# A change to a kernel

A Trainium2 kernel in raw Bass. Each change is traced through the code before it is run; then its result is given, and at the end why.

## The inputs

From the reference program:

~~~python
kernel_name = 'mk_vit_tower_d1_tok_img256_r4_248e32'
~~~

The reference program's inputs, by name, type and shape:

~~~text
x: float32 [32, 64, 64, 64]
L0_tok_ln_q_w: float32 [64]
L0_tok_ln_q_b: float32 [64]
L0_tok_Wq: float32 [64, 64]
L0_tok_ln_kv_w: float32 [64]
L0_tok_ln_kv_b: float32 [64]
L0_tok_Wkv: float32 [128, 64]
L0_tok_proj_w: float32 [64, 64]
L0_tok_proj_b: float32 [64]
L0_attn_Wx: float32 [64, 128]
L0_attn_bx: float32 [128]
L0_attn_Wbc: float32 [64, 256]
L0_attn_bbc: float32 [256]
L0_attn_Wd: float32 [64, 128]
L0_attn_bd: float32 [128]
L0_attn_Wy: float32 [128, 64]
L0_attn_by: float32 [64]
L0_ffn_w1s: float32 [255, 64]
L0_ffn_b1s: float32 [255]
L0_ffn_w2s: float32 [255, 64, 64]
L0_ffn_b2s: float32 [255, 64]
~~~

## The kernel

This version passes the check below. Parts that the changes do not touch are left out, as marked.

~~~python
import numpy as np
import concourse.bass as bass
from concourse import mybir
from contextlib import ExitStack
F32 = mybir.dt.float32
F32R = mybir.dt.float32r
ALU = mybir.AluOpType
ACT = mybir.ActivationFunctionType
AX = mybir.AxisListType
P = 128
B, C, HW = 32, 64, 64
S = 4
TH = HW // S
TOK = TH * TH
# ... lines 15 to 18 left out
TILES = B // 2
CH = 512
NCH = PIX // CH
ORDER = [0, 4, 2, 6, 1, 5, 3, 7]
EPS = 1e-5
def tokenizer(nc, ctx, A, h1, avg, cen):
    def sb(name, shape, dt=F32):
        return ctx.enter_context(nc.sbuf_tensor(name, shape, dt))
    def bank(name):
        return ctx.enter_context(nc.psum_tensor(name, [P, CH], F32))
    def sem(name):
        return ctx.enter_context(nc.semaphore(name))
# ... lines 31 to 60 left out
    sel = sb("sel", [P, 2, 32])
# ... lines 62 to 69 left out
    x_in = [sem(f"x_in{i}") for i in range(NX)]
    LOADS, CENTRED, MASKS = 16 * 6, 8, 32
    with ExitStack() as wctx:
        wsem = lambda n: wctx.enter_context(nc.semaphore(n))
        zeroed, loaded, masks, scaled, prod, folded = (wsem(n) for n in
            ("w_zeroed", "w_loaded", "w_masks", "w_scaled", "w_prod", "w_folded"))
        with nc.Block() as block:
            @block.sync
            def _(sp):
                for b in range(2):
                    sp.dma_start(vec[C * b:C * b + C, 0:5], A["tok_vectors"]).then_inc(loaded, 16)
                sp.dma_start(x[:, 0, :], x_v[0, :, :]).then_inc(x_in[0], 16)
                sp.wait_ge(zeroed, 2)
                for b in range(2):
# ... lines 84 to 86 left out
                    sp.dma_start(w_ld[s, :, s], w).then_inc(loaded, 16)
                    sp.dma_start(w_out[o, s], w[:, 3, :]).then_inc(loaded, 16)
                for t in range(1, NX):
                    sp.dma_start(x[:, t, :], x_v[t, :, :]).then_inc(x_in[t], 16)
                sp.wait_ge(loaded, LOADS)
            @block.gpsimd
            def _(pool):
                g = nc.gpsimd
                n = [0]
                def step(ins):
                    ins.then_inc(masks, 1)
                    n[0] += 1
                    pool.wait_ge(masks, n[0])
                def band(view, fill_outside, lo_base, lo_pat, lo_mul, hi_base, hi_pat, hi_mul):
                    step(g.affine_select(out=view, in_=view, compare_op=ALU.is_ge, fill=fill_outside, base=lo_base,
                                         pattern=lo_pat, channel_multiplier=lo_mul))
                    step(g.affine_select(out=view, in_=view, compare_op=ALU.is_ge, fill=fill_outside, base=hi_base,
                                         pattern=hi_pat, channel_multiplier=hi_mul))
# ... lines 105 to 109 left out
                step(g.affine_select(out=cen[:, :], in_=cen[:, :], compare_op=ALU.not_equal, fill=1.0, base=0,
                                     pattern=[[-1, P]], channel_multiplier=1))
# ... lines 112 to 127 left out
            def _(v):
                nc.vector.memset(w_ld[:, :, :], 0.0).then_inc(zeroed, 1)
                nc.vector.memset(w_out[:, :], 0.0).then_inc(zeroed, 1)
                v.wait_ge(loaded, LOADS)
                v.wait_ge(masks, CENTRED)
                for i, w in ((0, 0), (1, 2), (2, 2)):
                    nc.vector.tensor_scalar(w_sc[:, i, :], w_ld[:, i, :], vec[:, w:w + 1], None, ALU.mult).then_inc(scaled, 1)
                nc.vector.tensor_scalar(avg_px[:, :], avg[:, :], 1.0 / NP, None, ALU.mult).then_inc(folded, 1)
# ... lines 136 to 138 left out
                nc.vector.tensor_scalar(gq[:, :], b_k[0][:, 0:P], C ** -0.5 / NP, None, ALU.mult).then_inc(folded, 1)
                nc.vector.tensor_scalar(vec[:, 5:6], b_k[1][:, 0:1], C ** -0.5, None, ALU.mult).then_inc(folded, 1)
# ... lines 141 to 148 left out
            def _(pe):
                pe.wait_ge(scaled, 3)
# ... lines 151 to 162 left out
    done = {n: sem(n) for n in names.split()}
# ... lines 164 to 170 left out
    def _(sp):
        for t in range(NX, TILES):
            sp.wait_ge(done["kv_product"], NCH * (t - NX + 1))
            sp.wait_ge(done["moments"], t - NX + 1)
            sp.wait_ge(done["squared"], 4 * (t - NX + 1))
            sp.wait_ge(done["px_halved"], 2 * (t - NX + 1))
            sp.dma_start(x[:, t % NX, :], x_v[t, :, :]).then_inc(x_in[t % NX], 16)
    @block.scalar
    def _(act):
# ... lines 180 to 189 left out
        def pool_square(t):
# ... lines 191 to 195 left out
            a.activation(rs2[:, TOK:2 * TOK], rs2[:, 0:TOK], ACT.Square, scale=NP ** -0.5).then_inc(done["pooled_squared"], 1)
        def pool_bias(t):
# ... lines 198 to 200 left out
            a.activation(h1[:, TOK * t:TOK * t + TOK], rs2[:, 0:TOK], ACT.Identity, scale=1.0 / NP, bias=vec[:, 7:8]).then_inc(done["pooled_biased"], 1)
# ... lines 202 to 213 left out
        def q_rstd(t):
# ... lines 215 to 217 left out
            a.activation(rq[:, :], rq[:, :], ACT.Exp, scale=-0.5).then_inc(done["q_rstd"], 1)
# ... lines 219 to 244 left out
        def kv_rstd(t):
# ... lines 246 to 248 left out
            a.activation(rkv[:, :], rkv[:, :], ACT.Exp, scale=-0.5).then_inc(done["kv_rstd"], 1)
        def copy_v(t, n):
# ... lines 251 to 255 left out
            a.activation(v_sb[:, t % 2, n, :], b_v[n % 2][:, :], ACT.Copy).then_inc(done["v_copied"], 1)
# ... lines 257 to 352 left out
    def _(v):
# ... lines 354 to 365 left out
        def qk_mul(t, n):
# ... lines 367 to 374 left out
            d.tensor_tensor(qk[:, slot(n), :].rearrange("p (h s w) -> p h s w", s=S, w=HW),
                            b_k[n % 2][:, :].rearrange("p (h s w) -> p h s w", s=S, w=HW),
                            q4[:, t % 2, 2 * j:2 * j + 2, :].rearrange("p h (o w) -> p h o w", o=1).broadcast_to([P, 2, S, HW]),
                            ALU.mult).then_inc(done["qk_ready"], 1)
        def va_mul(t, n):
# ... lines 380 to 386 left out
            d.tensor_tensor(va[:, slot(n), :], b_a[n % 2][:, :], v_sb[:, t % 2, n, :], ALU.mult).then_inc(done["va_ready"], 1)
        def kv_var(t):
# ... lines 389 to 394 left out
            d.tensor_tensor(rkv[:, :], b_x[:, :], msq[:, :], ALU.subtract).then_inc(done["kv_var"], 1)
        hs = lambda a, h: a[:, 256 * h:256 * h + 256].rearrange("p (s w u) -> p s w u", s=S, u=S)
        hb = lambda a, h: a[:, TH * h:TH * h + TH].rearrange("p (a w u) -> p a w u", a=1, u=1).broadcast_to([P, S, TH, S])
        def scale_scores(t):
# ... lines 399 to 402 left out
            d.tensor_tensor(b_s[:, :], b_s[:, :], rkv[:, :], ALU.mult).then_inc(done["scores_scaled"], 1)
# ... lines 404 to 409 left out
        def shift_scores(t):
# ... lines 411 to 413 left out
            for h in range(2):
                d.tensor_tensor(hs(b_s, h), hs(b_s, h), hb(mx, h), ALU.subtract).then_inc(done["scores_shifted"], 1)
# ... lines 416 to 421 left out
        def scale_exps(t):
# ... lines 423 to 425 left out
            d.tensor_tensor(b_s[:, :], b_s[:, :], rkv[:, :], ALU.mult).then_inc(done["exps_scaled"], 1)
# ... lines 427 to 431 left out
        def weigh(t):
            if not live(t):
                return
            v.wait_ge(done["exps_scaled"], t + 1)
            v.wait_ge(done["exp_recip"], t + 1)
            if t > 0:
                v.wait_ge(done["a_spread"], 4 * t)
            for h in range(2):
                d.tensor_tensor(hs(a_sb, h), hs(b_s, h), hb(rc, h), ALU.mult).then_inc(done["weights"], 1)
        def q_var(t):
# ... lines 442 to 444 left out
            d.scalar_tensor_tensor(rq[:, :], rq[:, :], -1.0, b_x[:, TOK:2 * TOK], ALU.mult, ALU.add).then_inc(done["q_var"], 1)
        def q_scale(t):
# ... lines 447 to 452 left out
            d.tensor_tensor(qs[:, :], b_x[:, 0:TOK], rq[:, :], ALU.mult).then_inc(done["q_scaled"], 1)
# ... lines 454 to 490 left out
    def _(pe):
        mm = nc.tensor.matmul
        def kv(t, n):
# ... lines 494 to 505 left out
            mm(b_k[i][HI, :], w_kv[HI, 0, HI], px(t, j, HI), start=True, stop=True).then_inc(done["kv_product"], 1)
        def spread(t, i):
            if not live(t):
                return
            if i == 0:
                pe.wait_ge(done["weights"], 2 * t + 2)
# ... lines 512 to 514 left out
            lo, hi = ORDER[2 * i], ORDER[2 * i + 1]
# ... lines 516 to 518 left out
            mm(b_a[1][HI, :], e_sw[HI, hi, HI], a_sb[HI, :], start=True, stop=True).then_inc(done["a_spread"], 1)
        def scores(t, e):
# ... lines 521 to 523 left out
            if e == 0 and t > 0:
                pe.wait_ge(done["weights"], 2 * t)
# ... lines 526 to 547 left out
        def q_moments(t):
# ... lines 549 to 553 left out
            mm(b_x[:, :], avg_px[:, :], rs2[:, :], start=True, stop=True).then_inc(done["q_moments"], 1)
        def q_mm(t):
# ... lines 556 to 558 left out
            mm(b_x[:, 0:TOK], gq[:, :], rs2[:, 0:TOK], start=True, stop=True).then_inc(done["q_product"], 1)
        def out_mm(t):
# ... lines 561 to 568 left out
            mm(b_x[:, 0:TOK], w_out[:, :], pre4[:, :], start=True, stop=True).then_inc(done["attn_out"], 1)
        for t in range(TILES + 4):
# ... lines 571 to 573 left out
            spread(t - 3, 3)
# ... lines 575 to 580 left out
            spread(t - 2, 0)
            kv(t - 1, 6)
            q_moments(t)
            kv(t - 1, 7)
            spread(t - 2, 1)
            kv(t, 0)
            scores(t - 1, 1)
            q_mm(t)
            spread(t - 2, 2)
I32 = mybir.dt.int32
U32 = mybir.dt.uint32
BF16 = mybir.dt.bfloat16
N_ST = 128
# ... lines 594 to 612 stand in the diff
        return ctx.enter_context(nc.semaphore("r_" + name))
    w_p = sb("w_p", [P, 4, N_ST])
    w_d = sb("w_d", [P, 2, N_ST])
    w_y = sb("w_y", [P, C])
    b_p = sb("b_p", [P, 5])
    neg_d = sb("neg_d", [P, 1])
    w1 = sb("w1", [P, 256])
    b1 = sb("b1", [P, 256])
    pick = sb("pick", [P, P])
    eps = sb("eps", [P, 1])
    sq2, r2, sq3, r3 = (sb(n, [P, TOK]) for n in ("sq2", "r2", "sq3", "r3"))
    xn2, xn3, h2 = (sb(n, [P, 2, TOK]) for n in ("xn2", "xn3", "h2"))
# ... lines 625 to 627 left out
    pay = sb("pay", [P, 2, QC, ROW])
# ... lines 629 to 633 left out
    group_no, region = sb("group_no", [P, GRP]), sb("region", [P, GRP])
    hot = sb("hot", [P, QC + 1, GRP], BF16)
    tri, one = sb("tri", [P, P], BF16), sb("one", [P, P], BF16)
    base = sb("base", [P, 2, GRP])
    rank, slot, slot_i = sb("rank", [P, QC, GRP]), sb("slot", [P, QC]), sb("slot_i", [P, 2, QC], I32)
    fill = sb("fill", [P, ROW])
    iop, ones = sb("iop", [P, 1]), sb("ones", [P, GRP])
    count, blocks, block_end, ended, steps_on = (sb(n, [P, GRP]) for n in ("count", "blocks", "block_end", "ended", "steps_on"))
    blocks_i, lead, lead_on = sb("blocks_i", [P, GRP], I32), sb("lead", [P, GRP + 1]), sb("lead_on", [P, GRP])
    block_group, block_row, block_lead = (sb(n, [P, 1]) for n in ("block_group", "block_row", "block_lead"))
    lead_row = sb("lead_row", [1, P])
    def bank(name, n=1):
        return ctx.enter_context(nc.psum_tensor("s_" + name, [P, n, CH], F32))
    b_p2, b_g = bank("proj", 2), bank("logits", 2)
    b_d, b_l2, b_l3, b_t = (bank(n)[:, 0, :] for n in ("delta", "ln2", "ln3", "turn"))
    zeroed, loaded, consts, negated, filled, table, wt_ready = (sem(n) for n in "zeroed loaded consts negated filled table wt_ready".split())
    centred2, squared2, var2, ln2, rstd2, norm2 = (sem(n + "2") for n in "centred squared var ln rstd norm".split())
    centred3, squared3, var3, ln3, rstd3, norm3 = (sem(n + "3") for n in "centred squared var ln rstd norm".split())
    proj_bx, proj_c, proj_d = (sem("proj_" + n) for n in ("bx", "c", "d"))
    magnitude, exp_mag, log_mag, softplus, decayed, one_minus, gated, driven, scanned, gated_y, y_out, h2_ready = (sem(n) for n in
        "magnitude exp_mag log_mag softplus decayed one_minus gated driven scanned gated_y y_out h2_ready".split())
    h_rows, h_kept, x_rows, x_kept, logits, logits_kept = (sem(n) for n in "h_rows h_kept x_rows x_kept logits logits_kept".split())
    chosen, magnitudes, digit, grouped, hot_ready, ranked, ranks_used, rank_hot, slotted, slots_ready, weights, steps, group_row, tables_ready = (sem(n) for n in
        "chosen magnitudes digit grouped hot_ready ranked ranks_used rank_hot slotted slots_ready weights steps group_row tables_ready".split())
    scattered = [sem(f"scattered{q}") for q in range(2)]
    block = ctx.enter_context(nc.Block())
# ... lines 660 to 663 left out
    def half(b):
        return slice(C * b, C * b + C)
    @block.sync
    def _(sp):
        w = A["scan_weights"].rearrange("c (k n) -> c k n", k=4)
        for b in range(2):
            sp.dma_start(w_p[half(b), :, :], w).then_inc(loaded, 16)
        sp.dma_start(w_y[:, :], A["L0_attn_Wy"]).then_inc(loaded, 16)
        sp.wait_ge(zeroed, ZEROED)
        for b in range(2):
            sp.dma_start(w_d[half(b), b, :], w[:, 3, :]).then_inc(loaded, 16)
            sp.dma_start(b1[C * b:C * b + 1, 0:NODES], A["b1r"]).then_inc(loaded, 16)
        n = 0
        def ld(dst, src):
            nonlocal n
            sp.dma_start(dst, src).then_inc(table, 16)
            n += 16
        sp.wait_ge(consts, CONST_ALL)
        spare = rows_d[SPARE * BLK:SPARE * BLK + BLK, :]
        sp.dma_start(spare, fill[:, :]).then_inc(filled, 16)
        w2 = A["w2T"]
        for l in range(6):
            k, side = l // 2, l % 2
            n0, cn = 2 ** l - 1, 2 ** l
            if l == 5:
                ld(wt[half(side), :, k, :], w2[:, n0:n0 + cn, :])
                continue
            r = GRP // cn
            for v in range(cn):
                ld(wt[half(side), v * r:(v + 1) * r, k, :], w2[:, n0 + v:n0 + v + 1, :].broadcast_to([C, r, C]))
        for side in range(2):
            ld(wt[half(side), :, 3, :], w2[:, 63:127, :].rearrange("d (g u) o -> d g u o", u=2)[:, :, side, :])
            for m in range(2):
                ld(wt[half(side), :, 4 + m, :], w2[:, 127:255, :].rearrange("d (g u) o -> d g u o", u=4)[:, :, 2 * m + side, :])
        b2 = A["L0_ffn_b2s"]
# ... lines 699 to 711 stand in the diff
        pads = spare[0:BLK - 1, :].rearrange("(o r) c -> o (r c)", o=1)
        sp.dma_start(heads[:, 0:(BLK - 1) * ROW], pads.broadcast_to([GRP, (BLK - 1) * ROW])).then_inc(filled, 16)
        sp.wait_ge(table, n)
        sp.wait_ge(filled, 32)
        for q in range(2):
            sp.wait_ge(scattered[q], 8 * NT)
    @block.gpsimd
    def _(pool):
        g = nc.gpsimd
        n = [0]
        def step(ins):
            ins.then_inc(consts, 1)
            n[0] += 1
            pool.wait_ge(consts, n[0])
        step(g.memset(ident[:, :], 0.0))
        step(g.affine_select(out=ident[:, :], in_=ident[:, :], compare_op=ALU.not_equal, fill=1.0, base=0, pattern=[[-1, P]], channel_multiplier=1))
        step(g.memset(hot[:, QC, :], 0.0))
        step(g.iota(group_no[:, :], pattern=[[1, GRP]], base=0, channel_multiplier=0, allow_small_or_imprecise_dtypes=True))
        step(g.iota(region[:, :], pattern=[[REG * BLK, GRP]], base=BLK - 1, channel_multiplier=0, allow_small_or_imprecise_dtypes=True))
        step(g.iota(base[:, 0, :], pattern=[[REG * BLK, GRP]], base=BLK - 1, channel_multiplier=0, allow_small_or_imprecise_dtypes=True))
        step(g.memset(tri[:, :], 1.0))
        step(g.affine_select(out=tri[:, :], in_=tri[:, :], compare_op=ALU.is_ge, fill=0.0, base=-1, pattern=[[1, P]], channel_multiplier=-1))
        step(g.memset(one[:, :], 1.0))
        step(g.memset(ones[:, :], 1.0))
        step(g.iota(iop[:, :], pattern=[[0, 1]], base=0, channel_multiplier=1, allow_small_or_imprecise_dtypes=True))
        step(g.memset(fill[:, :], 0.0))
# ... lines 738 to 746 stand in the diff
            m[0] += 1
            return ins
        def path_weights(c):
            if not live(c):
                return
            q = c % 2
            pool.wait_ge(magnitudes, 2 * c + 2)
            if c > 1:
                pool.wait_ge(scattered[c % 2], 16 * QC * (c // 2))
            u = lambda k: pay[:, q, :, P0 + 6 + k]
            done(g.iota(pay[:, q, :, ID0:ID0 + 1].bitcast(I32), pattern=[[P, QC], [0, 1]], base=P * QC * c, channel_multiplier=1))
            done(g.tensor_tensor(u(1), pw[:, q, :, 0], bits[:, q, 5, :], ALU.mult))
            done(g.tensor_tensor(right[:, :], pw[:, q, :, 1], bits[:, q, 5, :], ALU.mult))
            pool.wait_ge(weights, m[0])
            done(g.tensor_tensor(u(0), pw[:, q, :, 0], u(1), ALU.subtract))
            done(g.tensor_tensor(left[:, :], pw[:, q, :, 1], right[:, :], ALU.subtract))
            done(g.tensor_tensor(u(5), right[:, :], bits[:, q, 6, :], ALU.mult))
            pool.wait_ge(weights, m[0])
            done(g.tensor_tensor(u(4), right[:, :], u(5), ALU.subtract))
            done(g.tensor_tensor(u(3), left[:, :], bits[:, q, 6, :], ALU.mult))
            pool.wait_ge(weights, m[0])
            done(g.tensor_tensor(u(2), left[:, :], u(3), ALU.subtract))
            pool.wait_ge(weights, m[0])
        def scatter(c):
            if not live(c):
                return
# ... lines 773 to 778 stand in the diff
            path_weights(c)
            scatter(c)
    @block.scalar
    def _(act):
        a = nc.scalar
        act.preload_act_table_set("natural_log_exp_and_others")
        act.dma_start(b_p[:, 0:4], A["scan_biases"]).then_inc(loaded, 16)
        for b in range(2):
            act.dma_start(b_p[half(b), 4:5], A["L0_attn_by"].rearrange("(c o) -> c o", o=1)).then_inc(loaded, 16)
            act.dma_start(w1[half(b), 0:NODES], A["w1T"]).then_inc(loaded, 16)
        act.wait_ge(zeroed, ZEROED)
        def square2(c, k):
# ... lines 791 to 805 left out
        def recip_std2(c, k):
# ... lines 807 to 809 left out
            a.activation(r2[:, :], r2[:, :], ACT.Exp, scale=-0.5).then_inc(rstd2, 1)
# ... lines 811 to 818 left out
        def mag_exp(c, k):
# ... lines 820 to 822 left out
            a.activation(mag[:, :], mag[:, :], ACT.Exp, scale=-1.0).then_inc(exp_mag, 1)
# ... lines 824 to 828 left out
        def decay_exp(c, k):
# ... lines 830 to 835 left out
            a.activation(decay[:, i % 2, :], pos[:, :], ACT.Exp, scale=-1.0, bias=neg_d[:, :]).then_inc(decayed, 1)
        def complement(c, k):
# ... lines 838 to 843 left out
            a.activation(om[:, i % 2, :], decay[:, i % 2, :], ACT.Identity, scale=-1.0, bias=1.0).then_inc(one_minus, 1)
# ... lines 845 to 860 left out
        def recip_std3(c, k):
# ... lines 862 to 864 left out
            a.activation(r3[:, :], r3[:, :], ACT.Exp, scale=-0.5).then_inc(rstd3, 1)
        def turned_rows(c, k, at):
            return pay[:, c % 2, 4 * k:4 * k + 4, at:at + C].rearrange("p (b f) c -> p f b c", b=2)
        def keep_h(c, k):
# ... lines 869 to 873 left out
            a.activation(turned_rows(c, k, H0), b_t[:, 0:TOK].rearrange("p (f b c) -> p f b c", f=2, b=2), ACT.Copy).then_inc(h_kept, 1)
        def keep_x(c, k):
# ... lines 876 to 880 left out
            a.activation(turned_rows(c, k, X0), b_t[:, 0:TOK].rearrange("p (f b c) -> p f b c", f=2, b=2), ACT.Copy).then_inc(x_kept, 1)
        def keep_logits(c, k, b):
# ... lines 883 to 888 left out
            a.activation(lg[:, c % 2, n:n + 2, :], b_g[:, b, :].rearrange("p (f n) -> p f n", f=2), ACT.Copy).then_inc(logits_kept, 1)
        def path_mags(c):
# ... lines 891 to 894 left out
            if c > 1:
                act.wait_ge(scattered[c % 2], 16 * QC * (c // 2))
                act.wait_ge(weights, 9 * (c - 1))
            a.activation(pay[:, q, :, P0:P0 + 6], lg[:, q, :, 0:6], ACT.Abs).then_inc(magnitudes, 1)
# ... lines 899 to 932 left out
    def _(v):
        d = nc.vector
        d.memset(w_d[:, :, :], 0.0).then_inc(zeroed, 1)
        d.memset(b1[:, :], 0.0).then_inc(zeroed, 1)
        d.memset(eps[:, :], EPS).then_inc(zeroed, 1)
        d.memset(w1[:, NODES:256], 0.0).then_inc(zeroed, 1)
# ... lines 939 to 942 left out
        for b in range(2):
            d.memset(pick[C * b:C * b + 1, :], 1.0).then_inc(negated, 1)
        v.wait_ge(loaded, LOADS)
        d.tensor_scalar(neg_d[:, :], b_p[:, 3:4], -1.0, None, ALU.mult).then_inc(negated, 1)
        v.wait_ge(negated, 9)
        v.wait_ge(zeroed, ZEROED)
        two = lambda a: a.rearrange("p (b t) -> p b t", b=2)
        def normalise2(c, k):
# ... lines 951 to 957 left out
            d.tensor_tensor(xn2[:, i % 2, :], b_l2[:, 0:TOK], r2[:, :], ALU.mult).then_inc(norm2, 1)
        def gate(c, k):
# ... lines 960 to 964 left out
            d.scalar_tensor_tensor(two(om[:, i % 2, :]), b_p2[:, :, 0:TOK], b_p[:, 1:2], two(om[:, i % 2, :]), ALU.add, ALU.mult).then_inc(gated, 1)
        def drive_in(c, k):
# ... lines 967 to 970 left out
            d.scalar_tensor_tensor(two(drive[:, :]), b_p2[:, :, TOK:2 * TOK], b_p[:, 0:1], two(om[:, i % 2, :]), ALU.add, ALU.mult).then_inc(driven, 1)
        def scan(c, k):
# ... lines 973 to 977 left out
            for b in range(2):
                s = slice(TOK * b, TOK * b + TOK)
                d.tensor_tensor_scan(states[:, s], decay[:, i % 2, s], drive[:, s], 0.0, ALU.mult, ALU.add).then_inc(scanned, 1)
        def gate_y(c, k):
# ... lines 982 to 988 left out
            d.scalar_tensor_tensor(two(y[:, :]), b_p2[:, :, 0:TOK], b_p[:, 2:3], two(states[:, :]), ALU.add, ALU.mult).then_inc(gated_y, 1)
# ... lines 990 to 997 left out
        def residual(c, k):
# ... lines 999 to 1005 left out
            d.scalar_tensor_tensor(h2[:, i % 2, :], b_p2[:, 0, TOK:2 * TOK], b_p[:, 4:5], h1[:, TOK * i:TOK * i + TOK], ALU.add, ALU.add).then_inc(h2_ready, 1)
        def normalise3(c, k):
# ... lines 1008 to 1014 left out
            d.tensor_tensor(xn3[:, i % 2, :], b_l3[:, 0:TOK], r3[:, :], ALU.mult).then_inc(norm3, 1)
# ... lines 1016 to 1022 left out
        def choose_top(c):
# ... lines 1024 to 1026 left out
            if c > 1:
                v.wait_ge(weights, 9 * (c - 1))
# ... lines 1029 to 1034 left out
        def one_hot(c):
# ... lines 1036 to 1038 left out
            d.tensor_tensor(digits[:, :, :], bits[:, q, 0:5, :].rearrange("p l n -> p n l"),
                            pow2[:, :].rearrange("p (o l) -> p o l", o=1).broadcast_to([P, QC, 5]), ALU.mult).then_inc(digit, 1)
# ... lines 1041 to 1047 left out
            d.tensor_tensor(hot[:, 0:QC, :], grp[:, :].rearrange("p (n o) -> p n o", o=1).broadcast_to([P, QC, GRP]),
                            group_no[:, :].rearrange("p (o g) -> p o g", o=1).broadcast_to([P, QC, GRP]), ALU.is_equal).then_inc(hot_ready, 1)
        def slots(c):
# ... lines 1051 to 1054 left out
            d.tensor_tensor(rank[:, :, :], b_t[:, 0:QC * GRP].rearrange("p (n g) -> p n g", g=GRP),
                            base[:, q, :].rearrange("p (o g) -> p o g", o=1).broadcast_to([P, QC, GRP]), ALU.add).then_inc(ranks_used, 1)
            d.tensor_tensor(base[:, 1 - q, :], b_t[:, QC * GRP:(QC + 1) * GRP], base[:, q, :], ALU.add).then_inc(ranks_used, 1)
            v.wait_ge(ranks_used, 2 * c + 2)
            d.tensor_tensor(rank[:, :, :], rank[:, :, :], hot[:, 0:QC, :], ALU.mult).then_inc(rank_hot, 1)
# ... lines 1060 to 1087 left out
        def step(ins):
            ins.then_inc(steps, 1)
            n[0] += 1
            v.wait_ge(steps, n[0])
# ... lines 1092 to 1113 left out
        d.tensor_copy(gid[:, :], b_t[0:1, 0:P]).then_inc(tables_ready, 1)
        step(d.tensor_copy(lead_row[:, :], b_t[0:1, 2 * P:3 * P]))
        d.scalar_tensor_tensor(row0[:, :], b_t[0:1, P:2 * P], float(BLK), lead_row[:, :], ALU.mult, ALU.add).then_inc(tables_ready, 1)
    @block.tensor
    def _(pe):
        mm = nc.tensor.matmul
        def centre2(c, k):
# ... lines 1121 to 1125 left out
            mm(b_l2[:, 0:TOK], cen[:, :], h1[:, TOK * i:TOK * i + TOK], start=True, stop=True).then_inc(centred2, 1)
        def spread2(c, k):
# ... lines 1128 to 1130 left out
            mm(b_l2[:, TOK:2 * TOK], avg[:, :], sq2[:, :], start=True, stop=True).then_inc(var2, 1)
# ... lines 1132 to 1193 left out
        def centre3(c, k):
# ... lines 1195 to 1200 left out
            mm(b_l3[:, 0:TOK], cen[:, :], h2[:, i % 2, :], start=True, stop=True).then_inc(centred3, 1)
        def spread3(c, k):
# ... lines 1203 to 1205 left out
            mm(b_l3[:, TOK:2 * TOK], avg[:, :], sq3[:, :], start=True, stop=True).then_inc(var3, 1)
        def score(c, k):
# ... lines 1208 to 1213 left out
            for f in range(2):
                for b in range(2):
                    mm(b_g[:, b, 256 * f:256 * f + 256], xn3[half(b), i % 2, P * f:P * f + P], w1[half(b), :], start=True, stop=False)
                for b in range(2):
                    j = mm(b_g[:, b, 256 * f:256 * f + 256], pick[half(b), :], b1[half(b), :], start=False, stop=True)
            j.then_inc(logits, 1)
        def ranks(c):
# ... lines 1221 to 1225 left out
            n = (QC + 1) * GRP
            mm(b_t[:, 0:n], tri[:, :], flat, start=True, stop=False)
            for s in range(1, QC + 1):
                j = mm(b_t[:, GRP * s:n], one[:, :], flat[:, 0:n - GRP * s], start=False, stop=s == QC)
# ... lines 1230 to 1243 left out
            turn_h(t - 2, 0)
            project_y(t - 1, 0)
            centre2(t, 1)
            turn_x(t - 2, 0)
            project_bx(t - 1, 1)
            centre3(t - 1, 0)
            project_d(t, 0)
            spread3(t - 1, 0)
            project_c(t - 1, 1)
            turn_h(t - 2, 1)
            spread2(t, 1)
        pe.wait_ge(steps, 20)
# ... lines 1256 to 1422 stand in the diff
        h1, avg, cen = (top.enter_context(nc.sbuf_tensor(n, [P, w], F32)) for n, w in (("h1", TILES * TOK), ("avg", P), ("cen", P)))
        with ExitStack() as ctx:
            tokenizer(nc, ctx, A, h1, avg, cen)
# ... lines 1426 to 1435 stand in the diff
    return [node] + preorder(2 * node + 1, level + 1) + preorder(2 * node + 2, level + 1)
_INS = ["x", "L0_attn_Wy", "L0_attn_by", "L0_ffn_b2s"]
def kernel(**inputs):
    import concourse.bacc as bacc
    from concourse.bass_utils import run_bass_kernel_spmd
    arrays = {n: np.ascontiguousarray(inputs[n]) for n in _INS}
    order = preorder()
    arrays["tok_weights"] = np.ascontiguousarray(np.concatenate([np.asarray(inputs["L0_tok_" + n]) for n in ("Wq", "Wkv", "proj_w")]).T)
    arrays["tok_vectors"] = np.ascontiguousarray(np.stack([np.asarray(inputs["L0_tok_" + n]) for n in ("ln_q_w", "ln_q_b", "ln_kv_w", "ln_kv_b", "proj_b")], axis=1))
    arrays["scan_weights"] = np.ascontiguousarray(np.concatenate([np.asarray(inputs["L0_attn_" + n]) for n in ("Wx", "Wbc", "Wd")], axis=1))
    arrays["scan_biases"] = np.ascontiguousarray(np.concatenate([np.asarray(inputs["L0_attn_" + n]) for n in ("bx", "bbc", "bd")]).reshape(4, N_ST).T)
    arrays["w1T"] = np.ascontiguousarray(np.asarray(inputs["L0_ffn_w1s"])[order].T)
# ... lines 1448 to 1450 left out
    A = {n: nc.dram_tensor("in_" + n, a.shape, mybir.dt.from_np(a.dtype), kind="ExternalInput").ap() for n, a in arrays.items()}
    out = nc.dram_tensor("out", (TOKENS, C), F32, kind="ExternalOutput").ap()
    program(nc, A, out)
    r = run_bass_kernel_spmd(nc, [{"in_" + n: a for n, a in arrays.items()}], core_ids=[0])
    return r.results[0]["out"].reshape(B, TOK, C)
~~~

## The check

Each version is built for the chip and then run in the instruction-level simulator with its race detector on. The run must end, and the outputs must be finite and agree with the reference within bounds. A version can fail by a data race, a semaphore race, a deadlock, NaN or inf, wrong values, a read of memory that it has not written, or a refusal by the build. The simulator fills memory that was never written with NaN and refuses most reads of bytes that still belong to an earlier tile. The race detector takes semaphore waits and drains, with what follows from them, as order. Queue order serves between TensorE's matmuls and transposes, except in the row-tile case below; on another engine it does not order a compute instruction's write after an earlier compute instruction's read, whatever the distance. It also counts as data races, when nothing orders them, two engines on one PSUM bank and 32-partition quadrant, reads included; two matmuls from different row tiles of one tiling mode into one bank and quadrant; and two Pool instructions in which different Q7 cores both read or both write the same 16 partitions, the cores being counted from each operand's start partition. A wait on an engine's compute instruction covers its earlier compute instructions. Most reads of SBUF or PSUM bytes last written under another tensor's name are refused, padding included.

## Change 1, to the kernel above

~~~diff
--- before.py
+++ after.py
@@ -594,19 +594,19 @@
 NODES = 255
 LEVELS = 8
 NT = TILES * 4
-ROW = 144
+ROW = 208
 UNITS = 12
 GRP = 32
 BLK = 128
 TOKENS = B * TOK
 NBLK = (TOKENS + GRP * (BLK - 1)) // BLK
 NBLK += -NBLK % 8
-X0, P0, H0, ID0 = 0, 64, 76, 140
+X0, P0, H0, ID0, K0 = 0, 128, 140, 204, 80
 KT = 7
 REG = TOKENS // BLK + 1
 SPARE = GRP * REG
 CHN, QC = TILES // 2, 8
-def scan_and_route(nc, ctx, A, h1, avg, cen, wt, gid, row0, ident, rows_d):
+def scan_and_route(nc, ctx, A, h1, avg, cen, wt, gid, row0, ident, ident_b, sel, rows_d):
     def sb(name, shape, dt=F32):
         return ctx.enter_context(nc.sbuf_tensor("r_" + name, shape, dt))
     def sem(name):
@@ -699,13 +699,13 @@
         for l in range(6):
             n0, cn = 2 ** l - 1, 2 ** l
             r = GRP // cn
-            q = P0 - 16 + l
+            q = P0 - K0 + l
             ld(wt[q:q + 1, :, 6, :].rearrange("q (v r) o -> q v r o", r=r),
                b2[n0:n0 + cn, :].rearrange("(q v r) o -> q v r o", q=1, r=1).broadcast_to([1, cn, r, C]))
         for l, per in ((6, 2), (7, 4)):
             n0, cn = 2 ** l - 1, 2 ** l
             for u in range(per):
-                q = P0 - 16 + (6 if l == 6 else 8) + u
+                q = P0 - K0 + (6 if l == 6 else 8) + u
                 ld(wt[q:q + 1, :, 6, :], b2[n0:n0 + cn, :].rearrange("(q g u) o -> q g u o", q=1, u=per)[:, :, u, :])
         sp.wait_ge(filled, 16)
         heads = rows_d[0:SPARE * BLK, :].rearrange("(g r) c -> g (r c)", g=GRP)
@@ -738,9 +738,15 @@
         step(g.iota(fill[:, ID0:ID0 + 1].bitcast(I32), pattern=[[0, 1]], base=TOKENS, channel_multiplier=0))
         step(g.memset(wt[:, :, 6, :], 0.0))
         v = wt[:, :, 6, :]
-        step(g.affine_select(out=v, in_=v, compare_op=ALU.not_equal, fill=1.0, base=-(H0 - 16), pattern=[[0, GRP], [-1, C]], channel_multiplier=1))
+        step(g.affine_select(out=v, in_=v, compare_op=ALU.not_equal, fill=1.0, base=-(H0 - K0), pattern=[[0, GRP], [-1, C]], channel_multiplier=1))
         for q in range(2):
             g.memset(pay[:, q, :, ID0 + 1:ROW], 0.0)
+        step(g.tensor_copy(ident_b[:, :], ident[:, :]))
+        step(g.memset(sel[:, :, :], 0.0))
+        v = sel[:, :, :].rearrange("p k (e c) -> p k e c", e=2)
+        for r in range(2):
+            for part in range(3):
+                step(g.affine_select(out=v, in_=v, compare_op=ALU.not_equal, fill=1.0, base=-(C * r + UNITS * part), pattern=[[-2, KT - 1], [-1, 2], [0, C]], channel_multiplier=1))
         m = [0]
         def done(ins):
             ins.then_inc(weights, 1)
@@ -773,6 +779,8 @@
             pool.wait_ge(slots_ready, c + 1)
             pool.wait_ge(h_kept, 2 * c + 2)
             pool.wait_ge(x_kept, 2 * c + 2)
+            done(g.tensor_copy(pay[:, c % 2, :, X0 + C:X0 + 2 * C], pay[:, c % 2, :, X0:X0 + C]))
+            pool.wait_ge(weights, m[0])
             for k in range(QC):
                 g.indirect_dma_start(rows_d, bass.IndirectOffsetOnAxis(ap=slot_i[:, c % 2, k:k + 1], axis=0), pay[:, c % 2, k, :], None).then_inc(scattered[c % 2], 16)
         for c in range(CHN):
@@ -1256,167 +1264,199 @@
         for at, col in ((0, block_group), (P, block_row), (2 * P, block_lead)):
             j = mm(b_t[0:1, at:at + P], col[:, :], ident[:, :], start=True, stop=True)
         j.then_inc(group_row, 1)
-def mix_blocks(nc, ctx, wt, gid, row0, ident, rows_d, out_d):
+def mix_blocks(nc, ctx, wt, gid, row0, ident, ident_b, sel, rows_d, out_d):
     def sb(name, shape, dt=F32):
         return ctx.enter_context(nc.sbuf_tensor(name, shape, dt))
+    def bank(name, shape=(P, 512), dt=F32):
+        return ctx.enter_context(nc.psum_tensor(name, list(shape), dt))
     def sem(name):
         return ctx.enter_context(nc.semaphore(name))
-    ROWS, RING, LOOKAHEAD = 8, 4, 6
-    PAIRS, TURN = NBLK // 2, ROWS // 2
-    TURNS, PEELED = NBLK // ROWS, 2
-    rows = sb("m_rows", [P, ROWS, ROW])
-    ids = sb("ids", [P, 2 * ROWS], I32)
-    xs = sb("m_xs", [P, RING, UNITS, C])
-    xsT = sb("m_xsT", [P, RING, KT, P])
-    w_cur = sb("m_w_cur", [P, RING, KT, C])
+    PAIRS = NBLK // 2
+    RING, ORING, PARTS, TURNS = 32, 16, 16, 4
+    GROUPS = [(0, 2), (2, 4), (4, 6), (6, 8), (8, 12), (12, 16)] + [(b, b + 8) for b in range(16, NBLK, 8)]
+    GROUP_OF = {b: n for n, (lo, hi) in enumerate(GROUPS) for b in range(lo, hi)}
+    rows = sb("m_rows", [P, RING, ROW])
+    rest = sb("m_rest", [P, PARTS, UNITS])
+    parts = sb("m_parts", [P, PARTS, C], BF16)
+    turns = sb("m_turns", [P, TURNS, 4, P])
+    partsT = sb("m_partsT", [P, 2, P], BF16)
+    xsT = sb("m_xsT", [P, 2, 2, KT - 1, P])
+    w_cur = sb("m_w_cur", [P, 4, KT, C])
     oT = sb("oT", [P, 2, P])
-    orow = sb("orow", [P, ROWS, C])
-    turned = [[ctx.enter_context(nc.psum_tensor(f"turned{i}{n}", [P, 512], F32)) for n in "ab"] for i in range(2)]
-    ob = [ctx.enter_context(nc.psum_tensor(f"mixed_bank{i}", [P, 512], F32)) for i in range(2)]
-    rb = [ctx.enter_context(nc.psum_tensor(f"back_bank{i}", [P, 512], F32)) for i in range(2)]
-    scaled, turned_a, turned_b, kept_a, kept_b, w_kept, mixed, mixed_kept, back, back_kept, ids_kept, weighed = (sem("m_" + n) for n in
-        "scaled turned_a turned_b kept_a kept_b w_kept mixed mixed_kept back back_kept ids_kept weighed".split())
-    rows_in = [sem(f"m_rows_in{i}") for i in range(ROWS)]
-    written = [sem(f"m_written{i}") for i in range(ROWS)]
+    orow = sb("orow", [P, ORING, C])
+    turned_bank, parts_bank = bank("turned_bank"), bank("parts_bank", (P, 1024), BF16)
+    spread_of = [bank(f"spread{h}", (P, 1024)) for h in range(2)]
+    mixed_bank, back_bank = bank("mixed_bank"), bank("back_bank")
+    zeroed, weighed, high, split, turned, turns_kept, partsT_kept, spread, scaled, w_kept, mixed, mixed_kept, back, back_kept = (sem("m_" + n) for n in
+        "zeroed weighed high split turned turns_kept partsT_kept spread scaled w_kept mixed mixed_kept back back_kept".split())
+    rows_in = [sem(f"m_rows_in{i}") for i in range(RING)]
+    written = [sem(f"m_written{i}") for i in range(ORING)]
     block = ctx.enter_context(nc.Block())
-    def due(n):
-        return not isinstance(n, int) or n > 0
     def there(m):
-        return not isinstance(m, int) or 0 <= m < PAIRS
-    def steps_of(eng, step, skew, ahead=0):
-        for m in range(-ahead, PEELED * TURN):
-            step(m // TURN, m % TURN)
-        with eng.Fori(PEELED, TURNS - ahead) as k:
-            for j in range(TURN):
-                step(k, j)
-        for m in range(PAIRS - TURN * ahead, PAIRS + skew):
-            step(m // TURN, m % TURN)
+        return 0 <= m < PAIRS
+    def weights_of(n):
+        lo, hi = GROUPS[n]
+        return rows[:, lo % RING:lo % RING + hi - lo, P0:P0 + UNITS]
+    def parts_of(n, s):
+        lo, hi = GROUPS[n]
+        return parts[:, lo % PARTS:lo % PARTS + hi - lo, UNITS * s:UNITS * s + UNITS]
+    def rest_of(n):
+        lo, hi = GROUPS[n]
+        return rest[:, lo % PARTS:lo % PARTS + hi - lo, :]
+    def groups_at(t, wide, narrow):
+        return [n for n, (lo, hi) in enumerate(GROUPS) if lo // 2 - (wide if hi - lo == 8 else narrow) == t]
     @block.sync
     def _(sp):
-        def load(k, i):
-            b = ROWS * k + i
-            if due(b - ROWS + 1):
-                sp.wait_ge(scaled, b - ROWS + 1)
-                sp.wait_ge(turned_b, b - ROWS + 1)
-                sp.wait_ge(ids_kept, b - ROWS + 1)
-            r = sp.value_load(row0[0:1, b:b + 1] if isinstance(b, int) else row0[0:1, bass.ds(b, 1)], min_val=0, max_val=SPARE * BLK)
-            sp.dma_start(rows[:, i, :], rows_d[bass.ds(r, BLK), :]).then_inc(rows_in[i], 16)
-        for i in range(ROWS):
-            load(0, i)
-        with sp.Fori(1, TURNS) as k:
-            for i in range(ROWS):
-                load(k, i)
+        for b in range(NBLK):
+            if b >= RING:
+                sp.wait_ge(written[b % ORING], 16 * ((b - RING) // ORING + 1))
+            r = sp.value_load(row0[0:1, b:b + 1], min_val=0, max_val=SPARE * BLK)
+            sp.dma_start(rows[:, b % RING, :], rows_d[bass.ds(r, BLK), :]).then_inc(rows_in[b % RING], 16)
     @block.vector
     def _(v):
         d = nc.vector
-        def step(k, j):
-            m = TURN * k + j
+        def remainder(n):
+            v.wait_ge(weighed, n + 1)
+            v.wait_ge(high, n + 1)
+            d.tensor_tensor(rest_of(n), weights_of(n), parts_of(n, 0), ALU.subtract).then_inc(split, 1)
+        def middle(n):
+            v.wait_ge(split, 3 * n + 1)
+            d.tensor_copy(parts_of(n, 1), rest_of(n)).then_inc(split, 1)
+        def low(n):
+            v.wait_ge(split, 3 * n + 2)
+            d.tensor_tensor(parts_of(n, 2), rest_of(n), parts_of(n, 1), ALU.subtract).then_inc(split, 1)
+        def keep_parts(m):
+            v.wait_ge(turned, 2 * m + 2)
+            if m > 1:
+                v.wait_ge(spread, 2 * (m - 1))
+            d.tensor_copy(partsT[:, m % 2, :], parts_bank[:, 0:P]).then_inc(partsT_kept, 1)
+        def scale(m):
+            v.wait_ge(turns_kept, m + 1)
+            if m > 1:
+                v.wait_ge(mixed, m - 1)
             for h in range(2):
-                if there(m):
-                    b, i = 2 * m + h, 2 * j + h
-                    v.wait_ge(weighed, m + 1)
-                    if due(b - RING + 1):
-                        v.wait_ge(turned_a, b - RING + 1)
-                        v.wait_ge(turned_b, b - RING + 1)
-                    d.tensor_tensor(xs[:, i % RING, :, :], rows[:, i, X0:X0 + C].rearrange("p (o c) -> p o c", o=1).broadcast_to([P, UNITS, C]),
-                                    rows[:, i, P0:P0 + UNITS].rearrange("p (u o) -> p u o", o=1).broadcast_to([P, UNITS, C]), ALU.mult).then_inc(scaled, 1)
-                if there(m - 1):
-                    b, i = 2 * m - 2 + h, (2 * j - 2 + h) % ROWS
-                    v.wait_ge(turned_b, b + 1)
-                    if due(m - 2):
-                        v.wait_ge(mixed, m - 2)
-                    d.tensor_copy(xsT[:, i % RING, 4:KT, :], turned[h][1][:, 0:3 * P].rearrange("p (u n) -> p u n", u=3)).then_inc(kept_b, 1)
-            if there(m - 2):
-                v.wait_ge(mixed, m - 1)
-                if due(m - 3):
-                    v.wait_ge(back, m - 3)
-                d.tensor_copy(oT[:, j % 2, :], ob[j % 2][:, 0:P]).then_inc(mixed_kept, 1)
-        steps_of(v, step, 2)
+                x = turns[:, m % TURNS, h:h + 1, :].broadcast_to([P, KT - 1, P])
+                v.wait_ge(spread, 2 * m + h + 1)
+                d.tensor_tensor(xsT[:, m % 2, h, :, :], spread_of[h][:, 0:(KT - 1) * P].rearrange("p (k n) -> p k n", k=KT - 1), x, ALU.mult).then_inc(scaled, 1)
+        def keep_mixed(m):
+            v.wait_ge(mixed, m + 1)
+            if m > 1:
+                v.wait_ge(back, m - 1)
+            d.tensor_copy(oT[:, m % 2, :], mixed_bank[:, 0:P]).then_inc(mixed_kept, 1)
+        v.wait_ge(zeroed, 1)
+        for t in range(-1, PAIRS + 2):
+            if there(t):
+                keep_parts(t)
+            if there(t - 1):
+                scale(t - 1)
+            if there(t - 2):
+                keep_mixed(t - 2)
+            for n in groups_at(t, 3, 1):
+                remainder(n)
+            for n in groups_at(t, 2, 1):
+                middle(n)
+            for n in groups_at(t, 1, 1):
+                low(n)
     @block.scalar
     def _(act):
         a = nc.scalar
         act.preload_act_table_set("gelu_and_others")
-        def step(k, j):
-            m = TURN * k + j
-            if there(m + 1):
-                n = (j + 1) % TURN
-                q = k if j + 1 < TURN else k + 1
-                for i in (2 * n, 2 * n + 1):
-                    act.wait_ge(rows_in[i], 16 * (q + 1))
-                a.activation(rows[:, 2 * n:2 * n + 2, P0:P0 + UNITS], rows[:, 2 * n:2 * n + 2, P0:P0 + UNITS], ACT.Gelu).then_inc(weighed, 1)
+        def weigh(n):
+            lo, hi = GROUPS[n]
+            for b in range(lo, hi):
+                act.wait_ge(rows_in[b % RING], 16 * (b // RING + 1))
+            if lo >= PARTS:
+                act.wait_ge(turned, lo - PARTS + hi - lo)
+            a.activation(parts_of(n, 0), weights_of(n), ACT.Gelu).then_inc(high, 1)
+            act.wait_ge(high, n + 1)
+            a.activation(weights_of(n), weights_of(n), ACT.Gelu).then_inc(weighed, 1)
+        def keep_turns(m):
+            act.wait_ge(turned, 2 * m + 2)
+            if m >= TURNS:
+                act.wait_ge(mixed, m - TURNS + 1)
+            a.activation(turns[:, m % TURNS, :, :].rearrange("p k n -> p (k n)"), turned_bank[:, :], ACT.Copy).then_inc(turns_kept, 1)
+        def keep_rows(m):
+            i = 2 * m % ORING
+            act.wait_ge(back, m + 1)
+            if 2 * m >= ORING:
+                for h in range(2):
+                    act.wait_ge(written[i + h], 16 * (2 * m // ORING))
+            a.activation(orow[:, i:i + 2, :], back_bank[:, 0:P].rearrange("p (b c) -> p b c", b=2), ACT.Copy).then_inc(back_kept, 1)
+        def keep_weights(m):
+            if m > 1:
+                act.wait_ge(mixed, m - 1)
             for h in range(2):
-                if there(m):
-                    b, i = 2 * m + h, 2 * j + h
-                    g = act.value_load(gid[0:1, b:b + 1] if isinstance(b, int) else gid[0:1, bass.ds(b, 1)], min_val=0, max_val=GRP - 1)
-                    if due(m - 1):
-                        act.wait_ge(mixed, m - 1)
-                    a.activation(w_cur[:, i % RING, :, :], wt[:, bass.ds(g, 1), :, :].rearrange("p o k c -> p (o k) c"), ACT.Copy).then_inc(w_kept, 1)
-                    act.wait_ge(turned_a, b + 1)
-                    a.activation(xsT[:, i % RING, 0:4, :], turned[h][0][:, :].rearrange("p (u n) -> p u n", u=4), ACT.Copy).then_inc(kept_a, 1)
-            if there(m - 2):
-                i = (2 * j - 4) % ROWS
-                act.wait_ge(back, m - 1)
-                q = k if j >= 2 else k - 1
-                if due(q):
-                    act.wait_ge(written[i], 16 * q)
-                    act.wait_ge(written[i + 1], 16 * q)
-                a.activation(orow[:, i:i + 2, :], rb[j % 2][:, 0:P].rearrange("p (b c) -> p b c", b=2), ACT.Copy).then_inc(back_kept, 1)
-        steps_of(act, step, 2, 1)
+                g = act.value_load(gid[0:1, 2 * m + h:2 * m + h + 1], min_val=0, max_val=GRP - 1)
+                a.activation(w_cur[:, (2 * m + h) % 4, :, :], wt[:, bass.ds(g, 1), :, :].rearrange("p o k c -> p (o k) c"), ACT.Copy).then_inc(w_kept, 1)
+        for t in range(-1, PAIRS + 3):
+            if there(t):
+                keep_turns(t)
+            if there(t - 3):
+                keep_rows(t - 3)
+            if there(t - 1):
+                keep_weights(t - 1)
+            for n in groups_at(t, 3, 1):
+                weigh(n)
     @block.tensor
     def _(pe):
         mm = nc.tensor.matmul
-        def step(k, j):
-            m = TURN * k + j
+        def turn(m):
+            pe.wait_ge(split, 3 * (GROUP_OF[2 * m] + 1))
+            if m > 0:
+                pe.wait_ge(turns_kept, m)
+                pe.wait_ge(partsT_kept, m)
             for h in range(2):
-                if there(m):
-                    b, i = 2 * m + h, 2 * j + h
-                    pe.wait_ge(scaled, b + 1)
-                    if due(b - 1):
-                        pe.wait_ge(kept_a, b - 1)
-                    for u in range(4):
-                        t = nc.tensor.transpose(turned[h][0][:, P * u:P * u + P], xs[:, i % RING, 2 * u:2 * u + 2, :].rearrange("p a c -> p (a c)"), ident[:, :])
-                    t.then_inc(turned_a, 1)
-                    if due(b - 1):
-                        pe.wait_ge(kept_b, b - 1)
-                    for u in range(2):
-                        nc.tensor.transpose(turned[h][1][:, P * u:P * u + P], xs[:, i % RING, 8 + 2 * u:10 + 2 * u, :].rearrange("p a c -> p (a c)"), ident[:, :])
-                    pe.wait_ge(weighed, m + 1)
-                    nc.tensor.transpose(turned[h][1][:, 2 * P:3 * P], rows[:, i, 16:ROW], ident[:, :]).then_inc(turned_b, 1)
-            if there(m - 1):
-                i = (2 * j - 2) % RING
-                pe.wait_ge(kept_a, 2 * m)
-                pe.wait_ge(kept_b, 2 * m)
-                pe.wait_ge(w_kept, 2 * m)
-                if due(m - 2):
-                    pe.wait_ge(mixed_kept, m - 2)
-                for u in range(KT):
-                    for h in range(2):
-                        t = mm(ob[(j + 1) % 2][C * h:C * h + C, 0:P], w_cur[:, i + h, u, :], xsT[:, i + h, u, :], start=u == 0, stop=u == KT - 1)
-                t.then_inc(mixed, 1)
-            if there(m - 2):
-                pe.wait_ge(mixed_kept, m - 1)
-                if due(m - 3):
-                    pe.wait_ge(back_kept, m - 3)
-                nc.tensor.transpose(rb[j % 2][:, 0:P], oT[:, j % 2, :], ident[:, :]).then_inc(back, 1)
-        steps_of(pe, step, 2)
+                nc.tensor.transpose(turned_bank[:, P * h:P * h + P], rows[:, (2 * m + h) % RING, X0:X0 + P], ident[:, :])
+            for h in range(2):
+                t = nc.tensor.transpose(turned_bank[:, P * (2 + h):P * (3 + h)], rows[:, (2 * m + h) % RING, K0:K0 + P], ident[:, :])
+            t.then_inc(turned, 1)
+            i = 2 * m % PARTS
+            nc.tensor.transpose(parts_bank[:, 0:P], parts[:, i:i + 2, :].rearrange("p b c -> p (b c)"), ident_b[:, :]).then_inc(turned, 1)
+        def spread_weights(m):
+            pe.wait_ge(partsT_kept, m + 1)
+            if m > 0:
+                pe.wait_ge(scaled, 2 * m)
+            for k in range(KT - 1):
+                for h in range(2):
+                    half = slice(C * h, C * h + C)
+                    t = mm(spread_of[h][:, P * k:P * k + P], sel[half, k, :], partsT[half, m % 2, :], start=True, stop=True)
+                    if k == KT - 2:
+                        t.then_inc(spread, 1)
+        def mix(m):
+            pe.wait_ge(scaled, 2 * m + 2)
+            pe.wait_ge(turns_kept, m + 1)
+            pe.wait_ge(w_kept, 2 * m + 2)
+            if m > 0:
+                pe.wait_ge(mixed_kept, m)
+            for k in range(KT):
+                for h in range(2):
+                    x = xsT[:, m % 2, h, k, :] if k < KT - 1 else turns[:, m % TURNS, 2 + h, :]
+                    t = mm(mixed_bank[C * h:C * h + C, 0:P], w_cur[:, (2 * m + h) % 4, k, :], x, start=k == 0, stop=k == KT - 1)
+            t.then_inc(mixed, 1)
+        def turn_back(m):
+            pe.wait_ge(mixed_kept, m + 1)
+            if m > 0:
+                pe.wait_ge(back_kept, m)
+            nc.tensor.transpose(back_bank[:, 0:P], oT[:, m % 2, :], ident[:, :]).then_inc(back, 1)
+        for t in range(PAIRS + 3):
+            if there(t):
+                turn(t)
+            if there(t - 3):
+                turn_back(t - 3)
+            if there(t - 1):
+                spread_weights(t - 1)
+            if there(t - 2):
+                mix(t - 2)
     @block.gpsimd
     def _(pool):
-        def take_ids(b):
-            pool.wait_ge(rows_in[b % ROWS], 16 * (b // ROWS + 1))
-            if b >= 2 * ROWS:
-                pool.wait_ge(written[b % ROWS], 16 * (b // ROWS - 1))
-            nc.gpsimd.tensor_copy(ids[:, b % (2 * ROWS):b % (2 * ROWS) + 1], rows[:, b % ROWS, ID0:ID0 + 1].bitcast(I32)).then_inc(ids_kept, 1)
-        for b in range(LOOKAHEAD):
-            take_ids(b)
+        nc.gpsimd.memset(parts[:, :, :], 0.0).then_inc(zeroed, 1)
         for b in range(NBLK):
-            if b + LOOKAHEAD < NBLK:
-                take_ids(b + LOOKAHEAD)
-            pool.wait_ge(ids_kept, b + 1)
+            pool.wait_ge(rows_in[b % RING], 16 * (b // RING + 1))
             pool.wait_ge(back_kept, b // 2 + 1)
-            nc.gpsimd.indirect_dma_start(out_d, bass.IndirectOffsetOnAxis(ap=ids[:, b % (2 * ROWS):b % (2 * ROWS) + 1], axis=0), orow[:, b % ROWS, :], None,
-                                         bounds_check=TOKENS - 1, oob_is_err=False).then_inc(written[b % ROWS], 16)
-        for i in range(ROWS):
-            pool.wait_ge(written[i], 16 * TURNS)
+            nc.gpsimd.indirect_dma_start(out_d, bass.IndirectOffsetOnAxis(ap=rows[:, b % RING, ID0:ID0 + 1].bitcast(I32), axis=0), orow[:, b % ORING, :], None,
+                                         bounds_check=TOKENS - 1, oob_is_err=False).then_inc(written[b % ORING], 16)
+        for i in range(ORING):
+            pool.wait_ge(written[i], 16 * (NBLK // ORING))
 def program(nc, A, out):
     rows_d = nc.dram_tensor("rows_by_group", ((SPARE + 1) * BLK, ROW), F32, kind="Internal").ap()
     with ExitStack() as top:
@@ -1426,10 +1466,12 @@
         wt = top.enter_context(nc.sbuf_tensor("wt", [P, GRP, KT, C], F32))
         gid, row0 = (top.enter_context(nc.sbuf_tensor(n, [1, P], I32)) for n in ("gid", "row0"))
         ident = top.enter_context(nc.sbuf_tensor("ident", [P, P], F32))
+        ident_b = top.enter_context(nc.sbuf_tensor("ident_b", [P, P], BF16))
+        sel = top.enter_context(nc.sbuf_tensor("unit_sel", [P, KT - 1, P], BF16))
         with ExitStack() as ctx:
-            scan_and_route(nc, ctx, A, h1, avg, cen, wt, gid, row0, ident, rows_d)
+            scan_and_route(nc, ctx, A, h1, avg, cen, wt, gid, row0, ident, ident_b, sel, rows_d)
         with ExitStack() as ctx:
-            mix_blocks(nc, ctx, wt, gid, row0, ident, rows_d, out)
+            mix_blocks(nc, ctx, wt, gid, row0, ident, ident_b, sel, rows_d, out)
 def preorder(node=0, level=0):
     if level == LEVELS - 1:
         return [node]
~~~

### Trace

1. The diff, hunk by hunk.
   - Constants: `ROW` 144 to 208, `P0` 128, `H0` 140, `ID0` 204, new `K0` 80. `scan_and_route` gains `ident_b`, `sel`.
   - Bias loads: `P0 - 16` becomes `P0 - K0`.
   - Pool constants: identity base `-(H0 - K0)`, a bf16 `ident_b`, a selector `sel`, eight more `step`s on `consts`.
   - `scatter`: one more `done`, a copy of x into `pay` columns 64:128, then a wait on `weights`.
   - `mix_blocks` is rewritten: new SBUF rings (`rows` 32, `orow` 16, `parts` 16, `turns` 4), eight PSUM banks, 14 named semaphores plus 32 plus 16, unrolled loops on all engines.
   - `program` allocates `ident_b` and `unit_sel` and passes them.

2. Row layout. Columns: x 0:64, copy 64:128, weights 128:140, h 140:204, id 204, zeros 205:208. The transposed window `K0:K0 + P` is 80:208, 128 wide. Weights sit at window rows 48..59, which is `P0 - K0` = 48; h sits at 60..123, which is `H0 - K0` = 60. Rows 0..47 carry x and meet zeros in `wt[:, :, 6, :]`. `fill` spans all 208 columns, and `pay[:, q, :, ID0 + 1:ROW]` zeroes 205:208. Every column of a scattered row has a writer.

3. Pool constants. `consts` waits in `step` use its own running count. `CONST_ALL` stands in left-out lines; the added steps come after all those it formerly counted, so a smaller value remains reachable. For `sel`, the zero condition is p = 64r + 12·part + 2k + e, and `partsT` row 64b + 12s + u holds block b, part s, unit u. These agree. `sel` is zeroed before the selects, each followed by a wait.

4. `weights` counts. `path_weights` has nine `done`s and `scatter` now adds a tenth. `path_mags` and `choose_top` still wait for `9 * (c - 1)`. Question: is chunk c-2 covered? For c = 2, 9 is enough. For c = 4 the value is 27, while chunk 2 runs 21..29; the 28th, `u(3)`, still reads `bits[:, q, 6, :]`. For c = 7, 54 is only the fourth `done` of chunk 5. `path_mags` is rescued by `act.wait_ge(scattered[c % 2], 16 * QC * (c // 2))`, since that scatter follows the nine. `choose_top` has left-out lines and no such printed wait; an order could come through `keep_h` and the transposes on PE, whose waits are also left out. This stays an open possibility of a write on `bits` racing a Pool read.

5. The added copy itself. It waits `x_kept` 2c+2; its destination was read by the scatter of c-2, which `path_weights` waits for. `pool.wait_ge(weights, m[0])` orders the DMA after it. Legal Pool operands in SBUF.

6. PSUM in `mix_blocks`: `turned_bank` 2048 bytes, `parts_bank` 1024 bf16 = 2048 bytes, two `spread` tensors of 4096 bytes each (two banks each), `mixed_bank`, `back_bank`. 1+1+4+1+1 = 8 banks, exactly the space. Spread matmuls for h = 0 use rows 0..63 and for h = 1 rows 64..127, hence different row tiles, but their outputs are different tensors in different banks. The bf16 transpose writes a unit-step, even run of 128, the form in which each element lands at its own address by the Trainium skill's PSUM page.

7. SBUF in `mix_blocks`: the largest parts are 26,624 for `rows`, 12,288 for `xsT`, 8,192 for `turns`, 7,168 for `w_cur`; in all about 63 KB beside about 78 KB kept. Far below the limit.

8. Groups. `NBLK` is 95 raised to 96, `PAIRS` 48. `GROUPS` are (0,2), (2,4), (4,6), (6,8), (8,12), (12,16), (16,24) to (88,96): 16 groups. Ring reuse of `parts`: for (16,24), `act.wait_ge(turned, 8)`; `turned` rises by 2 per pair, so pairs 0..3, blocks 0..7, the old owners of slots 0..7. For (88,96), 80 means pairs 0..39, blocks 0..79. Closed for reuse.

9. `rows` reuse. Block 32 waits `written[0]` at 16, block 48 waits `written[0]` at 32, which is block 16, the earlier owner of slot 16. `written[0]` for block 16 cannot start before `keep_rows(8)` has waited for 16, so no mixed increments meet the wait.

10. First touches of `parts`. Writers: Pool `nc.gpsimd.memset(parts[:, :, :], 0.0).then_inc(zeroed, 1)`, ACT `a.activation(parts_of(n, 0), weights_of(n), ACT.Gelu).then_inc(high, 1)`, and DVE `middle` and `low`. Who waits on `zeroed`? DVE alone: `v.wait_ge(zeroed, 1)`. On ACT, t = -1: `there(-1)` is false, `there(-4)` and `there(-2)` are false, and `groups_at(-1, 3, 1)` gives n = 0, since 0 // 2 - 1 = -1. `weigh(0)` waits `rows_in[0]` and `rows_in[1]` at 16; `lo >= PARTS` is false, so `turned` is not waited for. It then writes `parts[:, 0:2, 0:12]`.

11. Can those waits carry Pool's memset to ACT? `rows_in` is raised by SP's DMAs. SP for b = 0 and 1 skips `if b >= RING`, does a `value_load` and issues the load; nothing there waits on Pool. Entry to the block comes before both the memset and the activation, so it orders neither after the other. Thus Pool's write and ACT's write of the same bytes are unordered. If the memset lands later, the high parts become zero; even where it finishes first, no semaphore says so.

12. Later groups. `weigh(1)` to `weigh(5)` also have `lo` below 16. ACT first waits on something following `zeroed` at `keep_turns(0)` in t = 0, through `turned`, `split` and DVE. By then the first activation has been issued. The gap is only in t = -1, but it is there on every schedule.

13. Remaining pipeline. `turn(0)` waits `split` 3 and `keep_parts(0)` waits `turned` 2; DVE at t = -1 does remainder, middle, low of group 0, which ACT's t = -1 `weigh` feeds. `scale(m)` waits `mixed` for its `xsT` slot, `mix(m)` waits `scaled` 2m+2. At the end Pool waits 16 · 6 = 96 on each `written`. No cycle shows.

14. Weighing. The unordered memset against ACT's first write of `parts` is certain from printed lines and needs no special timing for a detector that counts only semaphores and drains. The short `weights` counts in `choose_top` come earlier in the program, but rest on unseen lines, and would be the same class. Forecast: a data race is reported.

Verdict before the run: it fails with a data race (chance of passing: 6 in 100).

### Result

The version failed with a data race.

~~~text
RaceCondition: Single-core race (core 0)
WRITE(m_parts) without proper synchronization with prior op WRITE(m_parts) which is Pool instruction #367, but this WRITE is only synchronized with Pool instructions through #366.
Prior Instruction I-13576 :  PL Memset out=[dt.bfloat16@m_parts_set:[[1024, 128], [1, 1024]]] mode=Const constant=0  update:S[m_zeroed]++1
Current Instruction I-9463 : ACT Activation wait:S[m_rows_in1]>=16 out=[dt.bfloat16@m_parts_set:[[1024, 128], [64, 2], [1, 12]]] in=[dt.float32@m_rows_set+128:[[6656, 128], [208, 2], [1, 12]], 0, 1, 0] func=ActivationFunctionType.Gelu  update:S[m_high]++1
~~~

## Trying a fix

Steps 10 to 12 found it: I-13576, Pool #367, is the `parts` memset, and I-9463 is `weigh(0)`, holding only `rows_in[1]` at 16. ACT needs `zeroed`. A related slip: at t = 5 `remainder(6)` raises `split` to 17, so `low(5)` misses `middle(5)`, and `turn(6)` misses `low(5)`.

~~~diff
--- before.py
+++ after.py
@@ -1352,5 +1352,5 @@
             if there(t - 2):
                 keep_mixed(t - 2)
-            for n in groups_at(t, 3, 1):
+            for n in groups_at(t, 2, 1):
                 remainder(n)
             for n in groups_at(t, 2, 1):
@@ -1389,4 +1389,5 @@
                 g = act.value_load(gid[0:1, 2 * m + h:2 * m + h + 1], min_val=0, max_val=GRP - 1)
                 a.activation(w_cur[:, (2 * m + h) % 4, :, :], wt[:, bass.ds(g, 1), :, :].rearrange("p o k c -> p (o k) c"), ACT.Copy).then_inc(w_kept, 1)
+        act.wait_ge(zeroed, 1)
         for t in range(-1, PAIRS + 3):
             if there(t):
~~~

ACT's first write now follows the memset, which waits for nothing, so no cycle arises. With wide remainders one step later, group 5 raises `split` to 18 at t = 5 before group 6 starts at t = 6, and all counts of the form 3n + k match again. No space is added. What remains is the short `9 * (c - 1)` in `choose_top`, likely covered by left-out waits since the message came from the later block, and faults still hidden in the rewrite. Chance of passing: 82 in 100.

The patched version stopped with an error in the simulator.

~~~text
RuntimeError: Attempt to update semaphore #108 m_written4 in software dma but it must start at 0 and instead its value is 9
~~~

### A second try, on top of the first

The first cause held but was incomplete: the `parts` race is gone, and an error it hid now shows. Blocks 0 to 3 scattered cleanly; `m_written4` holds 9 at block 4's scatter, where a Pool-issued DMA needs 0 at first use. Block 20 cannot be meant: `keep_rows(10)` waits for 16 first. So 9 is likely an earlier scope's count in a reused semaphore. The change takes 14 + 32 + 16 = 62 semaphores, against 12 + 8 + 8 = 28 before; `m_written4` is the 51st, so likely 50 were unused. Allocating `written` first would only move stale counts to `rows_in`. With 16 `rows_in`, each serving blocks b and b + 16, the total is 46. SP must then see load b - 16 complete before issuing load b, or mixed increments could satisfy a wait.

~~~diff
--- before.py
+++ after.py
@@ -1290,5 +1290,5 @@
     zeroed, weighed, high, split, turned, turns_kept, partsT_kept, spread, scaled, w_kept, mixed, mixed_kept, back, back_kept = (sem("m_" + n) for n in
         "zeroed weighed high split turned turns_kept partsT_kept spread scaled w_kept mixed mixed_kept back back_kept".split())
-    rows_in = [sem(f"m_rows_in{i}") for i in range(RING)]
+    rows_in = [sem(f"m_rows_in{i}") for i in range(ORING)]
     written = [sem(f"m_written{i}") for i in range(ORING)]
     block = ctx.enter_context(nc.Block())
@@ -1309,8 +1309,10 @@
     def _(sp):
         for b in range(NBLK):
+            if b >= ORING:
+                sp.wait_ge(rows_in[b % ORING], 16 * (b // ORING))
             if b >= RING:
                 sp.wait_ge(written[b % ORING], 16 * ((b - RING) // ORING + 1))
             r = sp.value_load(row0[0:1, b:b + 1], min_val=0, max_val=SPARE * BLK)
-            sp.dma_start(rows[:, b % RING, :], rows_d[bass.ds(r, BLK), :]).then_inc(rows_in[b % RING], 16)
+            sp.dma_start(rows[:, b % RING, :], rows_d[bass.ds(r, BLK), :]).then_inc(rows_in[b % ORING], 16)
     @block.vector
     def _(v):
@@ -1365,5 +1367,5 @@
             lo, hi = GROUPS[n]
             for b in range(lo, hi):
-                act.wait_ge(rows_in[b % RING], 16 * (b // RING + 1))
+                act.wait_ge(rows_in[b % ORING], 16 * (b // ORING + 1))
             if lo >= PARTS:
                 act.wait_ge(turned, lo - PARTS + hi - lo)
@@ -1453,5 +1455,5 @@
         nc.gpsimd.memset(parts[:, :, :], 0.0).then_inc(zeroed, 1)
         for b in range(NBLK):
-            pool.wait_ge(rows_in[b % RING], 16 * (b // RING + 1))
+            pool.wait_ge(rows_in[b % ORING], 16 * (b // ORING + 1))
             pool.wait_ge(back_kept, b // 2 + 1)
             nc.gpsimd.indirect_dma_start(out_d, bass.IndirectOffsetOnAxis(ap=rows[:, b % RING, ID0:ID0 + 1].bitcast(I32), axis=0), orow[:, b % ORING, :], None,
~~~

All 46 semaphores should fall within the 50 that came before `m_written4`, so each written one should start at 0. The counts on `rows_in` become 16 * (b // 16 + 1), and each further increment follows SP's wait for the earlier ones, so none is ambiguous. SP waits only on its own loads, which adds no cycle. The 32 row slots stay. The risk is that the reuse is inferred from unseen allocation, and that later blocks hide another fault. Chance of passing: 77 in 100.

The patched version passed the check.

The pass confirms that the patched version meets the check; it was not run on a chip. It cures the race and keeps the design. It clears no semaphore, and avoids the second stop only by using fewer of them. That 9 came from an earlier scope, and that 50 semaphores were unused, stays a guess at allocation not shown. No run tested the `remainder` hunk alone. SP now waits for load b - 16 before load b, so at most 16 of these loads are in flight, where the change allowed 32. The stale `9 * (c - 1)` waits could be mended too.

## Why change 1 failed

The deciding rule is in the Trainium skill's architecture overview: engines run in parallel and are ordered only by semaphores, so unsynchronised access to one memory is a real hazard. Before the change no buffer in `mix_blocks` was cleared by one engine and then first written by another, so no such wait was needed.

A chip could be harmed: a memset landing after the activation would zero the high parts. DVE waits for `zeroed` before any `remainder`, so the remainder would then be the whole weight, carried by two bf16 parts instead of three, with its lowest bits lost. How often that happens was not run.

The second stop has its own rule, in the skill's DMA page: a DMA's semaphore is dedicated and must be 0 at first DMA use. A semaphore carrying a count into its first DMA breaks it, and the message reports this for a Pool-issued one. With fewer semaphores in `mix_blocks` the stop went away, which fits reuse from an earlier scope without showing whose count it was.

The trace in hindsight. Steps 10 to 12 decided the reported race, and they hold.

Step 13 is incomplete: it traced `split` for group 0 only. The ordering fault at t = 5 was never reported by a run, and rests on the recount alone; the patched version removes it by moving the wide remainders.

Step 1 counted the new semaphores, but no step asked what values they start with.

Step 4's doubt rested on left-out lines. The patched version leaves those `weights` counts alone and passed, so the detector found no race there; which left-out wait gives the order is not shown.

To carry over. When a new buffer is cleared on one engine and used by others, check that each other engine's first access is ordered after the clear, directly or through other waits, including in a loop's prologue trips. When stages of different groups interleave on one counter, recount it where group sizes change. When a change adds many semaphores, ask also whether each one used by a DMA still starts at 0.
